# A change to a kernel

A Trainium2 kernel in raw Bass. Each change is traced through the code before it is run; then its result is given, and at the end why.

## The inputs

From the reference program:

~~~python
kernel_name = 'mk_conv_preact_d1_conv_nchw128_r2_c775bd'
_drawn_inputs = setup_inputs
def setup_inputs(seed: int=0):
    np.random.seed(seed)
    _w = jnp.asarray
    def _rec_inputs():
        import jax
        import jax.numpy as jnp
        _gk = jax.random.key(seed)
        x = -0.0002091 + 1 * jax.random.normal(jax.random.fold_in(_gk, 1), (32, 64, 56, 56), jnp.float32)
        return x
    x = _rec_inputs()
    def _L0_conv_setup():
        import jax, jax.numpy as jnp
        import numpy as np
        from jax import lax
        BN_EPS = 1e-05
        W_BITS = 8
        def quantize_weight(w, bits):
            qmax = 2.0 ** (bits - 1) - 1.0
            scale = jnp.max(jnp.abs(w)) / qmax
            wq = jnp.round(w / scale) * scale
            return w + lax.stop_gradient(wq - w)
        def conv3x3(x, w, b):
            y = lax.conv_general_dilated(x, w, window_strides=(1, 1), padding=((1, 1), (1, 1)), dimension_numbers=('NCHW', 'OIHW', 'NCHW'))
            return y + b[None, :, None, None]
        def batchnorm(x, gamma, beta):
            mu = jnp.mean(x, axis=(0, 2, 3), keepdims=True)
            var = jnp.var(x, axis=(0, 2, 3), keepdims=True)
            xhat = (x - mu) * lax.rsqrt(var + BN_EPS)
            return gamma[None, :, None, None] * xhat + beta[None, :, None, None]
        key = jax.random.key(seed)
        ks = jax.random.split(key, 5)
        N, C, H, W = (32, 64, 56, 56)
        x = jax.random.normal(ks[0], (N, C, H, W), dtype=jnp.float32)
        w1 = jax.random.normal(ks[1], (C, C, 3, 3), dtype=jnp.float32) * 0.05
        b1 = jax.random.normal(ks[2], (C,), dtype=jnp.float32) * 0.01
        w2 = jax.random.normal(ks[3], (C, C, 3, 3), dtype=jnp.float32) * 0.05
        b2 = jax.random.normal(ks[4], (C,), dtype=jnp.float32) * 0.01
        return {'x': x, 'w1': w1, 'b1': b1, 'gamma1': jnp.ones((C,), jnp.float32), 'beta1': jnp.zeros((C,), jnp.float32), 'w2': w2, 'b2': b2, 'gamma2': jnp.ones((C,), jnp.float32), 'beta2': jnp.zeros((C,), jnp.float32)}
    _L0_conv_all = _L0_conv_setup()
    _L0_conv_in = {k: v for k, v in _L0_conv_all.items() if k in ('w1', 'b1', 'gamma1', 'beta1', 'w2', 'b2', 'gamma2', 'beta2')}
    del _L0_conv_all
    return {'x': x, 'L0_conv_w1': _L0_conv_in['w1'], 'L0_conv_b1': _L0_conv_in['b1'], 'L0_conv_gamma1': _L0_conv_in['gamma1'], 'L0_conv_beta1': _L0_conv_in['beta1'], 'L0_conv_w2': _L0_conv_in['w2'], 'L0_conv_b2': _L0_conv_in['b2'], 'L0_conv_gamma2': _L0_conv_in['gamma2'], 'L0_conv_beta2': _L0_conv_in['beta2']}
def setup_inputs(seed=0):
    import zlib
    import numpy as np
    out = dict(_drawn_inputs(seed))
    spreads = {'L0_conv_gamma1': (1.0, 0.2),
     'L0_conv_beta1': (0.0, 0.1),
     'L0_conv_gamma2': (1.0, 0.2),
     'L0_conv_beta2': (0.0, 0.1)}
    factors = {}
    for name, (base, spread) in spreads.items():
        noise = np.random.default_rng([zlib.crc32(name.encode()), seed]).standard_normal(out[name].shape)
        drawn = base * np.exp(spread * noise) if base else spread * noise
        out[name] = jnp.asarray(drawn.astype(out[name].dtype))
    for name, factor in factors.items():
        out[name] = (out[name] * factor).astype(out[name].dtype)
    return out
~~~

## The kernel

This version passes the check below. Parts that the changes do not touch are left out, as marked.

~~~python
from contextlib import ExitStack
import concourse.bass as bass
from concourse import mybir
F32 = mybir.dt.float32
F16 = mybir.dt.float16
BF16 = mybir.dt.bfloat16
U32 = mybir.dt.uint32
ALU = mybir.AluOpType
ACT = mybir.ActivationFunctionType
AX = mybir.AxisListType
P = 128
GN_EPS = 1e-5
# ... lines 13 to 17 left out
BN_SCALE = 64.0
def conv_block_kernel(nc, x, w1, b1, g1, be1, w2, b2, g2, be2, out):
    NIMG, C, H, W = x.shape
    assert C == 64 and H == 56 and W == 56 and NIMG == 32
# ... lines 22 to 29 stand in the diff
    NT = C * 9
    RES = 13
    SPILL = NP - RES
    LEAD = 2
    NJ = 2
    NPC = 5
    BUF = (0, 1, 2, 1)
# ... lines 37 to 51 stand in the diff
    UNITS2 += [(RELOADED[2], KEPT[3]), (RELOADED[0], RELOADED[1])]
    VALUES2 = [SOURCE[NP - 1], *(u[0] for u in UNITS2[:6]), KEPT[3]]
    ORDER3 = [NT4 - 1, *range(NT4 - 1)]
    SUM_BUFFERS = [*(((PASSING, a), (SOURCE[NP - 2], a)) for a in range(2)), *(((UNITS2[k][1], 0), (UNITS2[k][1], 1)) for k in range(3))]
# ... lines 56 to 66 left out
    BN_GROUPS = ((12, 23, 24), (12, 24, 31, 32), (12, 24, 31, 32))
    assert sorted([*SUMMED, *BN_ORDER]) == [(t, q) for t in range(NP) for q in range(NQ)]
    ACT_MADE2 = list(range(3, NP, 2))
    SPILL_AT = (6, 8, 10)
    LOAD_BEHIND = {0: (5,), 1: (6,), 2: (7, 8), 3: (9, 10), 4: (11,), 5: (12,)}
    with ExitStack() as ctx:
        def sb(name, shape, dt):
            return ctx.enter_context(nc.sbuf_tensor(name, shape, dt))
        def psum(name, shape, dt):
# ... lines 76 to 92 stand in the diff
        identf = part(C)[0:C]
        identb = part(C // 2).bitcast(BF16)[0:C]
        wabsb = part(P)[0:C]
        par_rows = part(P)[0:32]
        par_gos = [slots[0:6, RES - 2, h * P:h * P + P] for h in range(2)]
        ones = part(P)
        idx = part(32)
        idxt = part(32)
        eye = part(32)
        neg_half = part(1)
# ... lines 103 to 111 stand in the diff
        wstat = sb("wstat", [P, 4], F32)
        qscale = sb("qscale", [P, 2], F32)
        evac_scale = sb("evac_scale", [P, 2], F32)
        pow2 = sb("pow2", [P, 2], F32)
        pabs = sb("pabs", [P, 2], F32)
        warm = sb("warm", [P, 1], F32)
        gn_tup = sb("gn_tup", [P, 2, NGN, 6], F32)
# ... lines 119 to 131 left out
        conv_ps = psum("conv_ps", [P, 3, 2, 512], F32)
        stat_ps = psum("stat_ps", [P, 512], F32)
        wt_ps = psum("wt_ps", [P, 2 * 512], BF16)
# ... lines 135 to 151 left out
        wmat_ready = sem("wmat_ready")
# ... lines 153 to 164 left out
        act_ready = sem("act_ready")
        direct_act = [sem(f"direct_act{n}") for n in (1, 2)]
        hi_ready = [sem(f"hi_ready{n}") for n in (1, 2)]
        lo_ready = [sem(f"lo_ready{n}") for n in (1, 2)]
        round_done = [sem(f"round_done{n}") for n in (1, 2)]
        evacuated = [sem(f"evacuated{n}") for n in (1, 2)]
# ... lines 171 to 174 left out
        bn_step = [sem(f"bn_step{z}") for z in range(3)]
        bn_sums = [sem(f"bn_sums{z}") for z in range(3)]
        bn_combined = [sem(f"bn_combined{z}") for z in range(3)]
        bn_chain = [sem(f"bn_chain{z}") for z in range(3)]
# ... lines 179 to 190 stand in the diff
        skip_loaded = sem("skip_loaded")
        skip_scaled = sem("skip_scaled")
        go_averages = sem("go_averages")
# ... lines 194 to 201 left out
        A1, B1 = bn_w[:, 0, 8:9], bn_w[:, 0, 9:10]
        def gn_s(t):
            return gn_all[:, 0, t % 2 * NT4 + t // 2:t % 2 * NT4 + t // 2 + 1]
        def gn_b(t):
# ... lines 206 to 252 stand in the diff
        def go_rows(t, k, a, h):
            i = 2 * PAIR2[2 * k]
            return t[i:i + 4].rearrange("j (c h) y w -> h (j c) (y w)", h=2)[h][:, a * HALF:(a + 1) * HALF]
        def sum_item(v):
            if v < NP:
                y, xs = SUM_BUFFERS[v % NB]
                return 0, ORDER3[v // 2], v % 2, granule(y), granule(xs)
# ... lines 260 to 263 left out
        def _(sp):
            for n in range(NGN):
                cols = slice(n * GN_CHUNK, (n + 1) * GN_CHUNK)
                sp.dma_start(slots[:, 0, cols], pair_view(x, 0)[:, cols]).then_inc(x0_loaded[n], 16)
            def load_in_quarters(t):
                n = PIX // 4
                for k in range(4):
                    sp.dma_start(slots[:, t, k * n:(k + 1) * n], pair_view(x, t)[:, k * n:(k + 1) * n]).then_inc(x_loaded[t], 16)
            for t in range(1, 4):
                load_in_quarters(t)
# ... lines 274 to 286 stand in the diff
                    load_in_quarters(later)
                if t in SPILL_AT:
                    n = SPILL_AT.index(t)
                    sp.wait_ge(bn_seen[0], BN_ORDER.index((n, NQ - 1)) + 1)
                    sp.dma_start(y1_spill[n], slots[:, n]).then_inc(y1_spilled[n], 16)
                if t - 1 in SPILL_AT:
# ... lines 293 to 331 stand in the diff
            def load_last_input(k):
                sp.dma_start(granule(X_LAST[k]), go_rows(x, ORDER2[k // 2], k % 2, 1)).then_inc(x_last_loaded[k], 16)
            def store_sum(v):
                h, k, a, y, _ = sum_item(v)
                semaphore = sums_stored[v % NB] if v < NP else out_stored
                w = HALF // PARTS[v]
                for n in range(PARTS[v]):
                    sp.wait_ge(out_ready, FIRST[v] + n + 1)
                    sp.dma_start(go_rows(out, k, a, h)[:, n * w:(n + 1) * w], y[:, n * w:(n + 1) * w]).then_inc(semaphore, 16)
            def sum_stored(v):
                sp.wait_ge(sums_stored[v % NB], 16 * (v // NB + 1))
            sp.wait_ge(gn_coef_ready, NP)
            for h in range(2):
                for b in range(2):
                    for r in range(2):
# ... lines 347 to 372 stand in the diff
            load_sum_input(2)
            load_sum_values(2)
            for v in range(NP):
# ... lines 376 to 411 left out
        def _(pool):
# ... lines 413 to 441 left out
            STEPS = 7
            for t in range(NJ, NP):
                m = t % 2
                base = STEPS * (t - NJ)
# ... lines 446 to 470 left out
            for a in range(4):
                rows = slice(32 * a, 32 * a + 32)
                for h in range(2):
                    made, cols = C * h + 32 * (a % 2), C * h + 32 * (1 - a % 2)
                    nc.gpsimd.tensor_copy(bn_avg[rows, cols:cols + 32], bn_avg[rows, made:made + 32]).then_inc(go_averages, 1)
                    pool.wait_ge(go_averages, 2 * a + h + 1)
        @block.scalar
        def _(sc):
            sc.dma_start(wraw[0], w1.rearrange("o i a b -> o (i a b)")).then_inc(weights_loaded[0], 16)
            for r, v in enumerate((b1, g1, be1, b2, g2, be2)):
                sc.dma_start(par_rows[r:r + 1].rearrange("r (h c) -> r h c", h=2),
                             v.rearrange("(r c) -> r c", r=1).unsqueeze(1).to_broadcast([1, 2, C])).then_inc(params_loaded, 16)
            sc.dma_start(wraw[1], w2.rearrange("o i a b -> o (i a b)")).then_inc(weights_loaded[1], 16)
            def hi_whole(t):
                sc.wait_ge(gn_coef_ready, t + 1)
                nc.scalar.activation(hi_of(t)[:, 0:PIX], slot_of(t)[:, 0:PIX], ACT.Identity, bias=gn_b(t),
                                     scale=gn_s(t)).then_inc(hi_ready[0], NQ)
# ... lines 488 to 531 stand in the diff
                    total = ysums[:, 0, n:n + 1]
                if (t, q) == (NP - 1, NQ - 1):
                    nc.scalar.activation(dst[:, 1], src[:, 1], ACT.Identity, bias=bias, scale=scale).then_inc(half_taken, 1)
                    sc.wait_ge(half_seen, 1)
                    dst, src = dst[:, 0], src[:, 0]
                nc.scalar.activation(dst, src, ACT.Identity, bias=bias, scale=scale, accum_out=total).then_inc(evacuated[0], 1)
            def evacuate2(n):
                k, q, h = n // NQ % NT4, n % NQ, n // (NQ * NT4)
                sc.wait_ge(round_done[1], n + 1)
                if n == 0:
                    sc.wait_ge(lo_ready[1], 2 * NQ)
# ... lines 543 to 549 stand in the diff
                    n = SUMMED.index((t, q))
                    if n >= 2:
                        sc.wait_ge(squared, n - 1)
                    nc.scalar.activation(squares[n % 2], conv_ps[:, BUF[q], :, 0:CH], ACT.Square, bias=par[:, 0:1],
                                         scale=evac_scale[:, 0:1], accum_out=ysums[:, 1, n:n + 1]).then_inc(squared, 1)
            def weight_round(n):
                sc.wait_ge(inverse_ready, n + 1)
                nc.scalar.activation(wraw[n], wraw[n], ACT.Identity, bias=pos_round,
                                     scale=wstat[0:C, n + 2:n + 3]).then_inc(rounded, 1)
            def weight_quantise(n, first, stop):
                if first == 0:
                    sc.wait_ge(rounded, n + 1)
                nc.scalar.activation(wq[n][:, first:stop], wraw[n].rearrange("o (i t) -> o t i", t=9)[:, first:stop], ACT.Identity,
                                     bias=neg_round).then_inc(quantised, 1)
            def gn_sqrt(t):
                sc.wait_ge(gn_var_ready, t + 1)
# ... lines 566 to 632 left out
            def sum_affine(v):
                h, k, a, y, _ = sum_item(v)
                m = PAIR2[2 * k] // 2
                if v < NP and v >= 2:
                    sc.wait_ge(values_loaded[v % NB], 16 * (v // NB + (1 if v % NB >= 2 else 0)))
                w = HALF // PARTS[v]
                for n in range(PARTS[v]):
                    nc.scalar.activation(y[:, n * w:(n + 1) * w], y[:, n * w:(n + 1) * w], ACT.Identity,
                                         bias=skip[h][:, 1, m:m + 1], scale=bn_w[:, 1 + h, 8:9]).then_inc(u_ready, 1)
            bn_sqrt(0)
            sc.wait_ge(bn_coef_ready[0], 1)
            sc.wait_ge(evac_scale_ready, 2)
# ... lines 645 to 648 left out
            evacuate2(1)
            hi2_whole(2)
            evacuate2(2)
# ... lines 652 to 665 stand in the diff
                evacuate2(NQ * k + 2)
            evacuate2(NQ * NT4 - 1)
            for s in range(2 * NT4):
                n = NQ * NT4 + 2 * s
# ... lines 670 to 672 left out
                if s == 3:
                    sc.wait_ge(bn_coef_ready[1], 1)
# ... lines 675 to 680 left out
            sc.wait_ge(bn_coef_ready[2], 1)
# ... lines 682 to 684 left out
        def _(dve):
# ... lines 686 to 717 left out
            def power_of_two():
# ... lines 719 to 726 left out
                setup_step(nc.vector.tensor_scalar(bn_affine[:, 0, 1:2], par[:, 2:3], pow2[:, 1:2], None, ALU.mult))
                for h in range(2):
                    setup_step(nc.vector.tensor_scalar(bn_affine[:, 1 + h, 0:1], par[:, 10 + 6 * h:11 + 6 * h], 0.5, None, ALU.mult))
                    setup_step(nc.vector.tensor_copy(bn_affine[:, 1 + h, 1:2], par[:, 11 + 6 * h:12 + 6 * h]))
            def conv1_matrix():
                dve.wait_ge(transposed, 1)
# ... lines 733 to 740 stand in the diff
                    if t >= 1:
                        dve.wait_ge(x_loaded[t], 64 if t < RES else 16)
                    if t >= 2:
                        dve.wait_ge(gn_aggregated, t - 1)
                for n in range(first, stop):
                    if t == 0:
                        dve.wait_ge(x0_loaded[n], 16)
                    ins = nc.vector.bn_stats(gn_tup[:, m, n, :], slots[:, t % RES, n * GN_CHUNK:(n + 1) * GN_CHUNK])
                if stop == NGN:
                    ins.then_inc(gn_tuples, 1)
# ... lines 751 to 758 left out
            def gn_variance(t):
# ... lines 760 to 765 left out
                nc.vector.tensor_scalar(tmp(2), gn_sum[:, m, 1:2], tmp(1), 2 * GN_EPS, ALU.add, ALU.add).then_inc(gn_var_ready, 1)
            def gn_coefficients(t):
# ... lines 768 to 773 left out
                gn_step(nc.vector.tensor_tensor(gn_s(t), tmp(5), tmp(3), ALU.mult))
                nc.vector.tensor_scalar(gn_b(t), gn_s(t), gn_sum[:, m, 0:1], -0.5, ALU.mult,
                                        ALU.mult).then_inc(gn_coef_ready, 1)
            acted = [0, 0]
            def apart(t, j):
                return t < 2 and j == 0
# ... lines 780 to 832 stand in the diff
            def bn_tuples(z, rows, ins=None):
                n = taken[z]
                g = sum(n >= stop for stop in BN_GROUPS[z])
                first = BN_GROUPS[z][g - 1] if g else 0
                if n == first and g:
                    dve.wait_ge(bn_sums[z], g)
                last = z == 0 and n + 1 == BN_GROUPS[0][-1]
                for s in range(2):
                    if last and s == 1:
                        ins.then_inc(half_seen, 1)
                        dve.wait_ge(half_taken, 1)
                    ins = nc.vector.bn_stats(bn_tup[:, 2 * (n - first) + s, :], rows[s])
                ins.then_inc(bn_seen[z], 1)
# ... lines 846 to 851 stand in the diff
                    if (t, q) == (NP - 1, NQ - 1):
                        dve.wait_ge(round_done[0], NQ * t + q + 1)
                        dve.wait_ge(evac_scale_ready, 1)
# ... lines 855 to 865 stand in the diff
                dve.wait_ge(bn_seen[z], stop)
                step(nc.vector.bn_aggr(bn_mv[:, :], bn_tup[:, 0:2 * (stop - first), :].rearrange("p a b -> p (a b)")))
                if raw:
                    scale = evac_scale[:, 0:1]
                    nc.vector.tensor_scalar(mean, mean, scale, par[:, 0:1], ALU.mult, ALU.add)
                    step(nc.vector.tensor_scalar(second, second, scale, scale, ALU.mult, ALU.mult))
                ins = nc.vector.scalar_tensor_tensor(out=second, in0=mean, scalar=mean, in1=second, op0=ALU.mult, op1=ALU.add)
                if stop == BN_GROUPS[z][-1]:
                    ins.then_inc(bn_sums[z], 1)
                    return
                step(ins)
                nc.vector.scalar_tensor_tensor(out=bn_acc[z][:, :], in0=bn_mv[:, :], scalar=float(stop - first),
                                               in1=bn_acc[z][:, :], op0=ALU.mult, op1=ALU.add).then_inc(bn_sums[z], 1)
                dve.wait_ge(bn_sums[z], BN_GROUPS[z].index(stop) + 1)
            def bn_add_summed():
                step = bn_steps[0]
                dve.wait_ge(evacuated[0], NQ * (NP - 1) + 1)
# ... lines 883 to 1028 left out
        def _(pe):
# ... lines 1030 to 1036 left out
            def weight_transposes(n):
                for tap in range(9):
                    if tap in (0, 5):
                        pe.wait_ge(quantised, 2 * n + (1 if tap == 0 else 2))
                    for h in range(2):
                        mm = nc.tensor.transpose(wt_ps[C * h:C * h + C, tap * C:tap * C + C], wq[n][:, tap, :], identb)
                mm.then_inc(transposed, 1)
# ... lines 1044 to 1058 stand in the diff
                for q in range(NQ):
                    if q == 3:
                        pe.wait_ge(evacuated[0], t * NQ + 2)
                    elif t >= 1:
                        pe.wait_ge(evacuated[0], t * NQ + (-3, 0, -1)[q])
# ... lines 1064 to 1066 left out
                    for part, ready in ((hi_all, hi_ready), (lo_all, lo_ready)):
# ... lines 1068 to 1071 left out
                        for n in range(9):
                            for a in range(2):
                                for b in range(2):
                                    mm = one_tile(t, n, part, q, a, b, n == 8 and part is lo_all)
# ... lines 1076 to 1100 stand in the diff
                        pe.wait_ge(evacuated[1], n - 2)
                    for low, ready in ((0, hi_ready), (1, lo_ready)):
                        if h == 0 and k == 0:
# ... lines 1104 to 1124 stand in the diff
            pe.wait_ge(ident_made, 1)
            pe.wait_ge(consts_set, 7)
            spread_absmax(0)
# ... lines 1128 to 1132 left out
            for h in range(2):
                mm = nc.tensor.transpose(params_ps[:, 6 + 6 * h:12 + 6 * h], par_gos[h], identf[0:6, 0:6])
            mm.then_inc(params_spread, 1)
            weight_transposes(0)
            keep_warm(1, 2)
            pe.wait_ge(wmat_ready, 1)
# ... lines 1139 to 1155 left out
            pe.wait_ge(evacuated[0], NQ * NP - 3)
            pe.wait_ge(squared, len(SUMMED))
            pe.wait_ge(wmat_ready, 2)
            keep_warm(1, 16)
            bn_combine(0)
# ... lines 1161 to 1182 stand in the diff
def kernel(**inputs):
    import numpy as _np
    import concourse.bacc as _bacc
    from concourse import mybir as _mybir
# ... lines 1187 to 1198 left out
~~~

## The check

Each version is built for the chip and then run in the instruction-level simulator with its race detector on. The run must end, and the outputs must be finite and agree with the reference within bounds. A version can fail by a data race, a semaphore race, a deadlock, NaN or inf, wrong values, a read of memory that it has not written, or a refusal by the build. The simulator fills memory that was never written with NaN and refuses most reads of bytes that still belong to an earlier tile.

## Change 1, to the kernel above

~~~diff
--- before.py
+++ after.py
@@ -22,8 +22,6 @@
     NP = NIMG // 2
     PIX = H * W
     J = H // 2
-    KB = J + 1
-    AREA = 2 * KB * W
     RB = 7
     CH = RB * W
     NQ = J // RB
@@ -37,15 +35,12 @@
     GN_CHUNK = 8 * W
     NGN = PIX // GN_CHUNK
     NT4 = NP // 2
-    GRAIN = AREA // 2
     HALF = PIX // 2
     PAIR2 = [*range(4, NP), *range(4)]
     SOURCE = [*((t + 4) % RES for t in range(RES - 1)), RES, RES + 1, 4, SPILL]
     KEPT = [RES, RES + 1, *SOURCE[:NP - 2]]
     assert KEPT[2] == SOURCE[NP - 2]
     PASSING = NP - 1
-    UNSTACKED = 2
-    MOVED = [32 * (t // 2 - UNSTACKED + 1) for t in range(NP)]
     ORDER2 = [*range(2, NT4), 1, 0]
     UNITS2 = [*((KEPT[2 * k], KEPT[2 * k + 1]) for k in ORDER2[:6])]
     RELOADED = {2: UNITS2[3][1], 0: UNITS2[4][1], 1: UNITS2[5][1]}
@@ -76,17 +71,17 @@
             return ctx.enter_context(nc.psum_tensor(name, shape, dt))
         def sem(name):
             return ctx.enter_context(nc.semaphore(name))
-        y1_spill = nc.dram_tensor("y1_spill", [SPILL, P, AREA], F32, kind="Internal").ap()
-        parts_spill = nc.dram_tensor("parts_spill", [SPILL, P, 2, AREA], F16, kind="Internal").ap()
+        y1_spill = nc.dram_tensor("y1_spill", [SPILL, P, PIX], F32, kind="Internal").ap()
+        parts_spill = nc.dram_tensor("parts_spill", [SPILL, P, 2, PIX], F16, kind="Internal").ap()
         y2_spill = nc.dram_tensor("y2_spill", [NT4 - 1, P, 2, HALF], F32, kind="Internal").ap()
-        slots = sb("slots", [P, RES, AREA], F32)
-        split = sb("split", [P, 2, 2, AREA], F16)
-        xa = sb("xa", [P, AREA], F32)
+        slots = sb("slots", [P, RES, PIX], F32)
+        split = sb("split", [P, 2, 2, PIX], F16)
+        xa = sb("xa", [P, PIX], F32)
         used = 0
         def part(n):
             nonlocal used
             used += n
-            assert used <= AREA
+            assert used <= PIX
             return xa[:, used - n:used]
         wraw = [part(NT)[0:C], part(NT)[0:C]]
         wq = [part(NT // 2).bitcast(BF16)[0:C].rearrange("o (t i) -> o t i", t=9) for _ in range(2)]
@@ -103,9 +98,9 @@
         pos_round = part(1)[0:C]
         ysums = part(2 * len(SUMMED)).rearrange("p (k n) -> p k n", k=2)
         ytotal = part(2)
-        squares = [part(CH).bitcast(BF16).rearrange("p (s m) -> p s m", s=2) for _ in range(2)]
         neg_round = part(1)[0:C]
-        wmat = [sb(f"wmat{n}", [P, 9, C], BF16) for n in (1, 2)]
+        wmat = [sb("wmat1", [P, 9, C], BF16), sb("wmat2", [P, 12, C], BF16)]
+        squares = [sb(f"squares{n}", [P, 2, CH], BF16)[:, :, :] for n in range(2)]
         bn_avg = sb("bn_avg", [P, P], F32)
         par = sb("par", [P, 18], F32)
         wabs = sb("wabs", [P, 2], F32)
@@ -179,12 +174,9 @@
         bn_var_ready = [sem(f"bn_var_ready{z}") for z in range(3)]
         bn_sd_ready = [sem(f"bn_sd_ready{z}") for z in range(3)]
         bn_coef_ready = [sem(f"bn_coef_ready{z}") for z in range(3)]
-        halo_done = sem("halo_done")
         y1_spilled = [sem(f"y1_spilled{n}") for n in range(SPILL)]
         y1_loaded = [sem(f"y1_loaded{n}") for n in range(SPILL)]
         act2_ready = sem("act2_ready")
-        upper_moved = [sem(f"upper_moved{n}") for n in range(2)]
-        stacked = [sem(f"stacked{n}") for n in range(2)]
         parts_spilled = [sem(f"parts_spilled{n}") for n in range(SPILL)]
         parts_loaded = [sem(f"parts_loaded{n}") for n in range(SPILL)]
         values_stored = [sem(f"values_stored{n}") for n in range(2)]
@@ -206,47 +198,42 @@
             return gn_all[:, 1, t % 2 * NT4 + t // 2:t % 2 * NT4 + t // 2 + 1]
         def pair_view(t, i):
             return t[2 * i:2 * i + 2].rearrange("n c h w -> (n c) (h w)")
-        def piece(ap, j):
-            flat = lambda a: a.rearrange("p s r w -> p s (r w)")
-            v = ap[:, 0:2 * (J - 1) * W].rearrange("p (s r w) -> p s r w", s=2, w=W)
-            first, stop = ((0, 10), (10, 17), (17, 24), (24, J - 1))[j]
-            return [flat(v[:, :, first:stop])] + ([ap[:, 2 * (J - 1) * W:PIX]] if j == 3 else [])
-        def piece2(ap, j):
-            v = ap.rearrange("p (s r w) -> p s r w", s=2, w=W)
-            first, stop = ((0, 9), (9, 16), (16, 23), (23, KB))[j]
-            return [v[:, :, first:stop].rearrange("p s r w -> p s (r w)")]
+        def piece(ap, ph, j):
+            first, stop = (((0, 15), (15, 29), (29, 43), (43, H)), ((0, 16), (16, 30), (30, 44), (44, H)))[ph][j]
+            return ap[:, first * W:stop * W]
         def granule(place):
             u, g = place
             if u < RES:
-                return slots[:, u, g * GRAIN:g * GRAIN + HALF]
+                return slots[:, u, g * HALF:(g + 1) * HALF]
             if u < NP - 1:
-                return split[:, u - RES, g].bitcast(F32)[:, 0:HALF]
-            return xa[:, g * GRAIN:g * GRAIN + HALF]
+                return split[:, u - RES, g].bitcast(F32)
+            return xa[:, g * HALF:(g + 1) * HALF]
         def parts_at(place):
             u, g = place
             if u < RES:
-                return slots[:, u].bitcast(F16)[:, g * AREA:(g + 1) * AREA]
+                return slots[:, u].bitcast(F16)[:, g * PIX:(g + 1) * PIX]
             return split[:, u - RES, g]
+        def unit_at(u):
+            if u < RES:
+                return slots[:, u]
+            return split[:, u - RES].rearrange("p h a -> p (h a)").bitcast(F32) if u < NP - 1 else xa[:, :]
         def source_of(t):
-            u = SOURCE[t]
-            return slots[:, u] if u < RES else split[:, u - RES].rearrange("p h a -> p (h a)").bitcast(F32)
+            return unit_at(SOURCE[t])
         def slot_of(t):
             return slots[:, t % RES]
         def hi_of(t):
             return split[:, t % 2, 0]
         def lo_of(t):
             return split[:, t % 2, 1]
-        def round_rows(t, q):
-            return slot_of(t).rearrange("p (s m) -> p s m", s=2)[:, :, W + q * CH:W + (q + 1) * CH]
-        def unit_values(u):
-            if u < RES:
-                return slots[:, u].rearrange("p (a m) -> p a m", a=2)[:, :, 0:HALF]
-            if u < NP - 1:
-                return split[:, u - RES].bitcast(F32)[:, :, 0:HALF]
-            return xa[:, :].rearrange("p (a m) -> p a m", a=2)[:, :, 0:HALF]
+        def round_of(ap, q):
+            return ap[:, 2 * q * CH:2 * (q + 1) * CH]
+        def by_parity(ap):
+            return ap.rearrange("p (r s w) -> p s r w", s=2, w=W)
+        def bank_rows(ap):
+            return ap.rearrange("p s (r w) -> p s r w", w=W)
         def round_values(n):
             k, q = n // NQ, n % NQ
-            return unit_values(PASSING if k < NT4 else VALUES2[k - NT4])[:, :, q * CH:(q + 1) * CH]
+            return round_of(unit_at(PASSING if k < NT4 else VALUES2[k - NT4]), q)
         spread_ps = stat_ps[:, 0:C]
         params_ps = stat_ps[:, C:C + 18]
         combined_ps = stat_ps[:, CH + 8:CH + 10]
@@ -274,13 +261,7 @@
             sp.wait_ge(round_done[0], 1)
             load_in_quarters(4)
             for t in range(NP):
-                s = t % RES
-                v = slots[:, s].rearrange("p (s r w) -> p s r w", s=2, w=W)
                 sp.wait_ge(evacuated[0], NQ * (t + 1))
-                if t >= 1:
-                    sp.wait_ge(halo_done, 32 * t)
-                sp.dma_start(v[C:P, :, 0, :], v[0:C, :, J, :]).then_inc(halo_done, 16)
-                sp.dma_start(v[0:C, :, 0, :], v[C:P, :, 1, :]).then_inc(halo_done, 16)
                 for later in LOAD_BEHIND.get(t, ()):
                     if later == RES - 1:
                         sp.wait_ge(lo_ready[0], NQ + 1)
@@ -293,39 +274,28 @@
                     n = SPILL_AT.index(t - 1)
                     sp.wait_ge(y1_spilled[n], 16)
                     sp.dma_start(slots[:, n, 0:PIX], pair_view(x, RES + n)).then_inc(x_loaded[RES + n], 16)
-            def move_lower(t):
+            def spill_parts(t):
                 sp.wait_ge(lo_ready[1], NQ * (t + 1))
-                sp.wait_ge(upper_moved[t % 2], MOVED[t] // 2)
-                for g in range(2):
-                    sp.dma_start(parts_at((KEPT[t], g))[C:P], parts_at((SOURCE[t], 0))[C * g:C * g + C]).then_inc(stacked[t % 2], 16)
-            def spill_parts(t):
-                if t < 2:
-                    for g in range(2):
-                        for low in range(2):
-                            sp.dma_start(parts_spill[t, C * low:C * low + C, g],
-                                         split[C * g:C * g + C, t, low]).then_inc(parts_spilled[t], 16)
-                else:
-                    unit = slots[:, KEPT[t]].bitcast(F16).rearrange("p (h a) -> p h a", h=2)
-                    sp.dma_start(parts_spill[t], unit).then_inc(parts_spilled[t], 64)
+                u = KEPT[t]
+                unit = slots[:, u].bitcast(F16).rearrange("p (h a) -> p h a", h=2) if u < RES else split[:, u - RES]
+                sp.dma_start(parts_spill[t], unit).then_inc(parts_spilled[t], 16)
             def reload_source(n):
-                sp.wait_ge(parts_spilled[n], 64)
+                sp.wait_ge(parts_spilled[n], 16)
                 sp.wait_ge(round_done[1], NQ * (n // 2 + 1))
                 sp.dma_start(source_of(RES - 1 + n), y1_spill[n]).then_inc(y1_loaded[n], 16)
-            def store_values(k, d):
-                cols = slice(2 * CH * d, 2 * CH * (d + 1))
-                sp.wait_ge(evacuated[1], NQ * k + 2 * d + 2)
-                sp.dma_start(y2_spill[k][:, :, cols], unit_values(PASSING)[:, :, cols]).then_inc(values_stored[d], 16)
+            def store_values(k, a):
+                sp.wait_ge(evacuated[1], NQ * k + 2 * a + 2)
+                sp.dma_start(y2_spill[k, :, a], granule((PASSING, a))).then_inc(values_stored[a], 16)
             def load_sum_input(v):
                 sp.dma_start(granule(SUM_BUFFERS[v % NB][1]), go_rows(x, ORDER3[v // 2], v % 2, 0)).then_inc(x3_loaded[v % NB], 16)
             def load_sum_values(v):
                 k = ORDER3[v // 2]
-                for d in range(2):
-                    sp.wait_ge(values_stored[d], 16 * (k + 1))
+                sp.wait_ge(values_stored[v % 2], 16 * (k + 1))
                 sp.dma_start(granule(SUM_BUFFERS[v % NB][0]), y2_spill[k, :, v % 2]).then_inc(values_loaded[v % NB], 16)
             def go_done(k):
                 sp.wait_ge(round_done[1], NQ * (NT4 + k + 1))
             def load_parts(t):
-                sp.wait_ge(parts_spilled[t], 64)
+                sp.wait_ge(parts_spilled[t], 16)
                 u = RELOADED[t]
                 unit = slots[:, u].bitcast(F16).rearrange("p (h a) -> p h a", h=2) if u < RES else split[:, u - RES]
                 sp.dma_start(unit, parts_spill[t]).then_inc(parts_loaded[t], 16)
@@ -347,26 +317,14 @@
                         j = 2 * r + b
                         sp.dma_start(skip[h][32 * j:32 * j + 32],
                                      gn_all[C * b + h:C * b + C:2, :, NT4 * r:NT4 * (r + 1)]).then_inc(skip_loaded, 16)
-            for k in range(NT4):
-                for t in (2 * k + 2, 2 * k + 3):
-                    if 2 * UNSTACKED <= t < NP:
-                        move_lower(t)
-                    if t % 2 == 0 and k > 0:
-                        store_values(k - 1, 1)
-                if k == 1:
-                    spill_parts(0)
-                if k == 2:
-                    reload_source(0)
-                    spill_parts(1)
-                if k == 3:
-                    reload_source(1)
-                    spill_parts(2)
-                if k == 4:
-                    reload_source(2)
-                if k < NT4 - 1:
-                    store_values(k, 0)
-            for a in range(2):
-                sp.wait_ge(stacked[a], MOVED[NP - 2 + a])
+            for t in range(SPILL):
+                spill_parts(t)
+            for k in range(NT4 - 1):
+                store_values(k, 0)
+                store_values(k, 1)
+                for n in ((0, 1), (2,))[k] if k < 2 else ():
+                    reload_source(n)
+            sp.wait_ge(lo_ready[1], NQ * (NP - 1))
             load_sum_input(0)
             load_sum_input(1)
             go_done(0)
@@ -488,44 +446,35 @@
             def hi_piece(t, j):
                 if j == 0:
                     sc.wait_ge(gn_coef_ready, t + 1)
-                for h, a in zip(piece(hi_of(t), j), piece(slot_of(t), j)):
-                    ins = nc.scalar.activation(h, a, ACT.Identity, bias=gn_b(t), scale=gn_s(t))
-                ins.then_inc(hi_ready[0], 1)
+                nc.scalar.activation(piece(hi_of(t), 0, j), piece(slot_of(t), 0, j), ACT.Identity, bias=gn_b(t),
+                                     scale=gn_s(t)).then_inc(hi_ready[0], 1)
             def source_there(t):
                 if RES - 1 <= t < NP - 1:
                     sc.wait_ge(y1_loaded[t - (RES - 1)], 16)
                 else:
-                    sc.wait_ge(halo_done, 32 * (PAIR2[t] + 1))
+                    sc.wait_ge(evacuated[0], NQ * (PAIR2[t] + 1))
             def hi2_whole(t):
                 source_there(t)
-                if t - 2 < 2 * UNSTACKED:
-                    sc.wait_ge(lo_ready[1], NQ * max(t - 1, 2))
-                else:
-                    sc.wait_ge(stacked[t % 2], MOVED[t - 2])
+                sc.wait_ge(lo_ready[1], NQ * max(t - 1, 2))
                 nc.scalar.activation(parts_at((KEPT[t], 0)), source_of(t), ACT.Relu, bias=B1, scale=A1).then_inc(hi_ready[1], NQ)
-            def move_upper(t):
-                sc.wait_ge(hi_ready[1], NQ * (t + 1))
-                sc.dma_start(parts_at((KEPT[t], 1))[0:C], parts_at((KEPT[t], 0))[C:P]).then_inc(upper_moved[t % 2], 16)
             def hi2_piece(t, j):
                 if j == 0:
                     source_there(t)
-                for h, a in zip(piece2(parts_at((KEPT[t], 0)), j), piece2(source_of(t), j)):
-                    ins = nc.scalar.activation(h, a, ACT.Relu, bias=B1, scale=A1)
-                ins.then_inc(hi_ready[1], 1)
+                nc.scalar.activation(piece(parts_at((KEPT[t], 0)), 1, j), piece(source_of(t), 1, j), ACT.Relu, bias=B1,
+                                     scale=A1).then_inc(hi_ready[1], 1)
             def act2_whole(t):
                 sc.wait_ge(hi_ready[1], NQ * (t + 1))
                 nc.scalar.activation(source_of(t), source_of(t), ACT.Relu, bias=B1, scale=A1).then_inc(act2_ready, 1)
             def hi_and_act(t, j):
                 hi_piece(t, j)
-                for a in piece(slot_of(t), j):
-                    ins = nc.scalar.activation(a, a, ACT.Identity, bias=gn_b(t), scale=gn_s(t))
-                ins.then_inc(act_ready, 1)
+                a = piece(slot_of(t), 0, j)
+                nc.scalar.activation(a, a, ACT.Identity, bias=gn_b(t), scale=gn_s(t)).then_inc(act_ready, 1)
             def act_whole(t):
                 a = slot_of(t)[:, 0:PIX]
                 nc.scalar.activation(a, a, ACT.Identity, bias=gn_b(t), scale=gn_s(t)).then_inc(act_ready, 1)
             def evacuate(t, q):
                 sc.wait_ge(round_done[0], NQ * t + q + 1)
-                dst, src, total = round_rows(t, q), conv_ps[:, BUF[q], :, 0:CH], None
+                dst, src, total = by_parity(round_of(slot_of(t), q)), bank_rows(conv_ps[:, BUF[q], :, 0:CH]), None
                 bias, scale = par[:, 0:1], evac_scale[:, 0:1]
                 if (t, q) in SUMMED:
                     n = SUMMED.index((t, q))
@@ -543,7 +492,7 @@
                 if h == 0 and k >= 1:
                     sc.wait_ge(values_stored[q // 2], 16 * k)
                     sc.wait_ge(bn_seen[1], n - NQ + 1)
-                nc.scalar.activation(round_values(n), conv_ps[:, n % 3, :, 0:CH], ACT.Identity, bias=par[:, 9 + 6 * h:10 + 6 * h],
+                nc.scalar.activation(by_parity(round_values(n)), bank_rows(conv_ps[:, n % 3, :, 0:CH]), ACT.Identity, bias=par[:, 9 + 6 * h:10 + 6 * h],
                                      scale=evac_scale[:, 1:2]).then_inc(evacuated[1], 1)
             def sum_squares(t, q):
                 if (t, q) in SUMMED:
@@ -652,14 +601,11 @@
             hi2_whole(3)
             act2_whole(3)
             hi2_whole(4)
-            move_upper(4)
             for k in range(1, NT4):
                 evacuate2(NQ * k - 1)
                 for t in (2 * k + 3, 2 * k + 4):
                     if t < NP:
                         hi2_whole(t)
-                        if t >= 2 * UNSTACKED:
-                            move_upper(t)
                     if t % 2 and t < NP:
                         act2_whole(t)
                     evacuate2(NQ * k + (0 if t % 2 else 1))
@@ -733,8 +679,11 @@
                 nc.vector.tensor_copy(wmat[0][:, :, :].rearrange("p t o -> p (t o)"), wt_ps[:, 0:NT]).then_inc(wmat_ready, 1)
             def conv2_matrix():
                 dve.wait_ge(transposed, 2)
-                nc.vector.tensor_scalar(wmat[1][:, :, :].rearrange("p t (h c) -> p t h c", h=2),
-                                        wt_ps[:, 0:NT].rearrange("p (t c h) -> p t h c", t=9, h=2), pow2[:, 0:1], None, ALU.mult).then_inc(wmat_ready, 1)
+                for half, first in ((slice(0, C), 3), (slice(C, P), 0)):
+                    ins = nc.vector.tensor_scalar(wmat[1][half, first:first + 9, :].rearrange("p t (h c) -> p t h c", h=2),
+                                                  wt_ps[half, 0:NT].rearrange("p (t c h) -> p t h c", t=9, h=2), pow2[half, 0:1], None,
+                                                  ALU.mult)
+                ins.then_inc(wmat_ready, 1)
             def gn_stats(t, first=0, stop=NGN):
                 m = t % 2
                 if first == 0:
@@ -780,53 +729,47 @@
             def area_of(t, j):
                 return slots[:, RES - 1] if apart(t, j) else slot_of(t)
             def act(t, j=None):
-                views = lambda ap: [ap[:, 0:PIX]] if j is None else piece(ap, j)
+                view = lambda ap: ap if j is None else piece(ap, 0, j)
                 if apart(t, j):
                     dve.wait_ge(gn_coef_ready, t + 1)
                 else:
                     dve.wait_ge(hi_ready[0], NQ * t + (NQ if j is None else j + 1))
-                for a, s in zip(views(area_of(t, j)), views(slot_of(t))):
-                    ins = nc.vector.tensor_scalar(a, s, gn_s(t), gn_b(t), ALU.mult, ALU.add)
-                ins.then_inc(direct_act[0], 1)
+                nc.vector.tensor_scalar(view(area_of(t, j)), view(slot_of(t)), gn_s(t), gn_b(t), ALU.mult,
+                                        ALU.add).then_inc(direct_act[0], 1)
                 acted[0] += 1
             def lo(t, j=None):
-                views = lambda ap: [ap[:, 0:PIX]] if j is None else piece(ap, j)
+                view = lambda ap: ap if j is None else piece(ap, 0, j)
                 dve.wait_ge(hi_ready[0], NQ * t + (NQ if j is None else j + 1))
                 made = (t, j) if (t, j) in ACT_MADE else (t, None)
                 if made in ACT_MADE:
                     dve.wait_ge(act_ready, ACT_MADE.index(made) + 1)
                 else:
                     dve.wait_ge(direct_act[0], acted[0])
-                for a, h, l in zip(views(area_of(t, j)), views(hi_of(t)), views(lo_of(t))):
-                    ins = nc.vector.tensor_tensor(l, a, h, ALU.subtract)
-                ins.then_inc(lo_ready[0], NQ if j is None else 1)
+                nc.vector.tensor_tensor(view(lo_of(t)), view(area_of(t, j)), view(hi_of(t)),
+                                        ALU.subtract).then_inc(lo_ready[0], NQ if j is None else 1)
             def act_and_lo(t, j=None):
                 act(t, j)
                 lo(t, j)
             def area2_of(t):
                 return xa[:, :] if t == 0 else source_of(t)
             def act2(t, j=None):
-                views = lambda ap: [ap] if j is None else piece2(ap, j)
+                view = lambda ap: ap if j is None else piece(ap, 1, j)
                 if t > 0:
                     dve.wait_ge(hi_ready[1], NQ * (t + 1) if j is None else 2 * j + t + 1)
-                for a, s in zip(views(area2_of(t)), views(source_of(t))):
-                    ins = nc.vector.tensor_scalar(a, s, A1, B1, ALU.mult, ALU.add)
-                ins.then_inc(direct_act[1], 1)
+                nc.vector.tensor_scalar(view(area2_of(t)), view(source_of(t)), A1, B1, ALU.mult, ALU.add).then_inc(direct_act[1], 1)
                 acted[1] += 1
-            def lo2_at(t):
-                return parts_at((KEPT[t], 1) if t < 2 * UNSTACKED else (SOURCE[t], 0))
             def lo2(t, j=None):
-                views = lambda ap: [ap] if j is None else piece2(ap, j)
+                view = lambda ap: ap if j is None else piece(ap, 1, j)
                 dve.wait_ge(hi_ready[1], NQ * (t + 1) if j is None else 2 * j + t + 1)
                 if t in ACT_MADE2:
                     dve.wait_ge(act2_ready, ACT_MADE2.index(t) + 1)
                 else:
                     dve.wait_ge(direct_act[1], acted[1])
-                for a, h, l in zip(views(area2_of(t)), views(parts_at((KEPT[t], 0))), views(lo2_at(t))):
-                    if t in ACT_MADE2:
-                        ins = nc.vector.tensor_tensor(l, a, h, ALU.subtract)
-                    else:
-                        ins = nc.vector.scalar_tensor_tensor(out=l, in0=a, scalar=0.0, in1=h, op0=ALU.max, op1=ALU.subtract)
+                a, h, l = view(area2_of(t)), view(parts_at((KEPT[t], 0))), view(parts_at((KEPT[t], 1)))
+                if t in ACT_MADE2:
+                    ins = nc.vector.tensor_tensor(l, a, h, ALU.subtract)
+                else:
+                    ins = nc.vector.scalar_tensor_tensor(out=l, in0=a, scalar=0.0, in1=h, op0=ALU.max, op1=ALU.subtract)
                 ins.then_inc(lo_ready[1], NQ if j is None else 1)
             bn_steps = [chain(s) for s in bn_step]
             taken = [0, 0, 0]
@@ -846,6 +789,8 @@
                 taken[z] += 1
                 if n + 1 == BN_GROUPS[z][g]:
                     bn_accumulate(z, first, n + 1, last)
+            def halves_of(ap):
+                return [ap[:, s * CH:(s + 1) * CH] for s in range(2)]
             def bn_stats(*rounds):
                 for t, q in rounds:
                     assert BN_ORDER[taken[0]] == (t, q)
@@ -855,11 +800,11 @@
                         rows = [conv_ps[:, BUF[q], s, 0:CH] for s in range(2)]
                     else:
                         dve.wait_ge(evacuated[0], NQ * t + q + 1)
-                        rows = [round_rows(t, q)[:, s] for s in range(2)]
+                        rows = halves_of(round_of(slot_of(t), q))
                     bn_tuples(0, rows)
             def bn_stats2(n):
                 dve.wait_ge(evacuated[1], n + 1)
-                bn_tuples(1 + n // (NQ * NT4), [round_values(n)[:, a] for a in range(2)])
+                bn_tuples(1 + n // (NQ * NT4), halves_of(round_values(n)))
             def bn_accumulate(z, first, stop, raw):
                 step = bn_steps[z]
                 mean, second = bn_mv[:, 0:1], bn_mv[:, 1:2]
@@ -1044,15 +989,14 @@
             TAPS = ((1, 1), (1, 0), (1, 2), (0, 1), (0, 0), (0, 2), (2, 1), (2, 0), (2, 2))
             def one_tile(t, n, part, q, a, b, last):
                 ky, kx = TAPS[n]
-                src = part[C * a:C * a + C, t % 2]
+                rows = part[C * a:C * a + C, t % 2].rearrange("p (r w) -> p r w", w=W)
                 bank = conv_ps[C * b:C * b + C, BUF[q], a, 0:CH].rearrange("p (r w) -> p r w", w=W)
                 w0, w1 = max(0, 1 - kx), min(W, W + 1 - kx)
-                lhs = wmat[0][C * a:C * a + C, ky * 3 + kx, :]
                 r0 = 1 if b == 0 and q == 0 and ky == 0 else 0
                 r1 = RB - 1 if b == 1 and q == NQ - 1 and ky == 2 else RB
-                rows = src[:, 0:PIX].rearrange("p (r w) -> p r w", w=W)
-                top = J * b + RB * q + ky - 1
-                return nc.tensor.matmul(bank[:, r0:r1, w0:w1], lhs, rows[:, top + r0:top + r1, w0 + kx - 1:w1 + kx - 1],
+                top = 2 * RB * q + b + ky - 1
+                return nc.tensor.matmul(bank[:, r0:r1, w0:w1], wmat[0][C * a:C * a + C, ky * 3 + kx, :],
+                                        rows[:, top + 2 * r0:top + 2 * r1 - 1:2, w0 + kx - 1:w1 + kx - 1],
                                         start=n == 0 and part is hi_all, stop=last)
             hi_all, lo_all = split[:, :, 0], split[:, :, 1]
             def conv(t, pieced=False, after=None):
@@ -1076,25 +1020,16 @@
                     mm.then_inc(round_done[0], 1)
                     if after and q in after:
                         after[q]()
-            def eighth(h, n, part, low, q, a, r, b, buf, last):
-                return tap_on_tile(part[C * a:C * a + C], wmat[1][C * a:C * a + C], h, n, q, a, r, b, buf, n == 0 and not low, last)
-            def quarter(h, n, plane, q, a, r, b, buf, last):
-                return tap_on_tile(plane, wmat[1], h, n, q, a, r, b, buf, n == 0, last)
-            def tap_on_tile(source, weights, h, n, q, a, r, b, buf, first, last):
-                ky, kx = TAPS[n]
-                j = 2 * r + b
-                bank = conv_ps[32 * j:32 * j + 32, buf, a, 0:CH].rearrange("p (r w) -> p r w", w=W)
+            def parity_tile(h, kx, taps, place, b, q, e, j, buf, first, last):
+                first_row, base, rows_of = ((0, 6, slice(0, P)), (0, 3, slice(0, P)), (-1, 0, slice(C, P)), (1, 9, slice(0, C)))[2 * taps + e]
+                rows = by_parity(parts_at(place)[rows_of])[:, b]
+                bank = conv_ps[32 * j:32 * j + 32, buf, e, 0:CH].rearrange("p (r w) -> p r w", w=W)
                 w0, w1 = max(0, 1 - kx), min(W, W + 1 - kx)
-                lhs = weights[:, ky * 3 + kx, 32 * h:32 * h + 32]
-                rows = source.rearrange("p (s r w) -> p s r w", s=2, w=W)[:, b]
-                top = RB * q + ky
-                r0 = 1 if a == 0 and q == 0 and ky == 0 else 0
-                r1 = RB - 1 if q == NQ - 1 and ky == 2 else RB
-                if a == 0 and q == NQ - 1 and ky == 2:
-                    nc.tensor.matmul(bank[:, RB - 1, w0:w1], lhs, rows[:, 0, w0 + kx - 1:w1 + kx - 1], start=False, stop=False)
-                return nc.tensor.matmul(bank[:, r0:r1, w0:w1], lhs, rows[:, top + r0:top + r1, w0 + kx - 1:w1 + kx - 1],
-                                        start=first, stop=last)
-            def go_unstacked(h, k, units):
+                top = RB * q + first_row
+                r0, r1 = max(0, -top), min(RB, J - top)
+                return nc.tensor.matmul(bank[:, r0:r1, w0:w1], wmat[1][rows_of, base + kx, 32 * h:32 * h + 32],
+                                        rows[:, top + r0:top + r1, w0 + kx - 1:w1 + kx - 1], start=first, stop=last)
+            def go(h, k, units, after=None):
                 for q in range(NQ):
                     n = NQ * (NT4 * h + k) + q
                     if n >= 3:
@@ -1104,21 +1039,12 @@
                             pe.wait_ge(ready[1], 2 * (q + 1))
                         elif h == 0 and q == 0:
                             pe.wait_ge(ready[1], 2 * NQ * (k + 1))
-                        for tap in range(9):
-                            for a in range(2):
-                                for r in range(2):
-                                    for b in range(2):
-                                        mm = eighth(h, tap, parts_at((units[r], low)), low, q, a, r, b, n % 3, tap == 8 and low == 1)
-                    mm.then_inc(round_done[1], 1)
-            def go(h, k, units, after=None):
-                for q in range(NQ):
-                    n = NQ * (NT4 * h + k) + q
-                    pe.wait_ge(evacuated[1], n - 2)
-                    for a in range(2):
-                        for tap in range(9):
-                            for r in range(2):
-                                for b in range(2):
-                                    mm = quarter(h, tap, parts_at((units[r], a)), q, a, r, b, n % 3, tap == 8)
+                        for kx in (1, 0, 2):
+                            for taps in range(2):
+                                for e in range(2):
+                                    for j in range(4):
+                                        mm = parity_tile(h, kx, taps, (units[j // 2], low), j % 2, q, e, j, n % 3,
+                                                         low == 0 and kx == 1 and taps == 0, low == 1 and kx == 2 and taps == 1)
                     mm.then_inc(round_done[1], 1)
                     if after and q in after:
                         after[q]()
@@ -1161,22 +1087,13 @@
             keep_warm(1, 18)
             pe.wait_ge(evacuated[0], NQ * NP)
             for k in range(NT4):
-                units = (KEPT[2 * k], KEPT[2 * k + 1])
-                if k < UNSTACKED:
-                    go_unstacked(0, k, units)
-                else:
-                    for r in range(2):
-                        pe.wait_ge(stacked[r], MOVED[2 * k + r])
-                    go(0, k, units)
+                go(0, k, (KEPT[2 * k], KEPT[2 * k + 1]))
             go(1, 0, UNITS2[0], {1: lambda: bn_combine(1)})
             for k in range(1, NT4):
                 for t in RELOADED:
                     if RELOADED[t] in UNITS2[k] and ORDER2[k] == t // 2:
                         pe.wait_ge(parts_loaded[t], 16)
-                if ORDER2[k] == 1:
-                    go_unstacked(1, k, UNITS2[k])
-                else:
-                    go(1, k, UNITS2[k])
+                go(1, k, UNITS2[k])
             bn_combine(2)
 _INS = ['x', 'L0_conv_w1', 'L0_conv_b1', 'L0_conv_gamma1', 'L0_conv_beta1',
         'L0_conv_w2', 'L0_conv_b2', 'L0_conv_gamma2', 'L0_conv_beta2']
~~~

### Trace

1. The hunks in order.
   - Constants: `KB`, `AREA`, `GRAIN`, `UNSTACKED` and `MOVED` go.
   - Buffers: `slots`, `split`, `xa` and the DRAM spills shrink from 3248 to 3136 columns; `squares` leaves `xa`; `wmat[1]` gets 12 taps.
   - Semaphores: `halo_done`, `upper_moved` and `stacked` go.
   - Views: `piece` takes a phase; `unit_at`, `round_of`, `by_parity` and `bank_rows` are new.
   - SP: halo copies and `move_lower` go; `spill_parts`, `store_values` and their loop are rewritten.
   - ACT: `move_upper` goes; `source_there`, `hi2_whole` and the evacuations change.
   - DVE: `conv2_matrix`, `act`, `lo`, `act2`, `lo2` and the statistics rows change.
   - PE: `one_tile` works by row parity; `parity_tile` and a single `go` replace five functions.

2. Space. The columns saved are 112*4*14 bytes for `slots` and `xa` plus 112*2*4 for `split`, 7168 bytes. Added are 2*2*392*2 = 3136 for `squares` and 384 for `wmat[1]`, so total use falls. In `xa`, the printed parts come to about 2300 columns plus `2 * len(SUMMED)`, and at most 64 rounds exist, so the sum stays under 3136.

3. Conv1 geometry. Output partition half b is now row parity and bank a the image. `top = 2 * RB * q + b + ky - 1` with step 2: for q=0, b=0, ky=0, `top` is -1 and r0=1, giving rows 1 to 11, six rows. For q=3, b=1, ky=2, `top` is 44 and r1=6, giving rows 44 to 54, six rows. Both fit the output slice.

4. Does evacuating round q overwrite input still needed by `lo`? It writes rows 14q to 14q+13 of the slot. Phase 0 pieces end at 15, 29, 43 and 56, and round q reads up to row 14q+14. Pieces 0 to q together therefore cover both the reads and the overwritten rows. The conv wait lines are left out, but the piece counts keep their meaning.

5. Conv2 taps. Unit columns are (row pair, image, w), with partitions by parity. For an even output row (e=0), `taps=0` uses base 6: the lower half, stored from index 3, gives ky=1, and the upper half gives ky=2, both at row R. `taps=1` gives the upper half at row R-1 with ky=0. For e=1, base 3 gives lower ky=0 and upper ky=1; base 9 gives lower ky=2 at R+1. All nine taps are right. The corners that `conv2_matrix` does not write, lower 0:3 and upper 9:12, are never read by `parity_tile`.

6. Start flags. The start matmul is `low == 0 and kx == 1 and taps == 0`, whose `first_row` is 0, so all 7 rows and 56 columns are covered. Each (e, j) has its own bank and 32-partition quadrant, so a clear touches only its own group, as the Trainium skill's PSUM page describes the zero region. No partial sum is lost.

7. `conv2_matrix` issues two `tensor_scalar` writes and increments after the second. The ScalarE and VectorE queues are strict FIFO by the skill's PSUM page; the two writes are to disjoint halves and both are on that one queue. Nothing here fails on the printed lines.

8. Conv2 unit reuse. `KEPT[t]` equals `SOURCE[t-2]` for t≥2. `hi2_whole(t)` waits for `lo_ready[1]` at `NQ * max(t - 1, 2)`. For t=2 the value is 8, not 4; for t=4 it is 12; for t=14 it is 52, meaning `lo2(12)` is done. The `max` shows that units 0 and 1 must both be counted before unit 0 is known complete.

9. The piece order for units 0 and 1 follows from the waits. `lo2` waits for `hi_ready[1]` at `2 * j + t + 1`: unit 0 piece 0 is 1, unit 1 piece 0 is 2, unit 0 piece 1 is 3. `go` at k=0 waits for `2 * (q + 1)` before using piece q of both units. So increments alternate: after 4, each unit has pieces 0 and 1 only; unit 0's piece 3 is increment 7.

10. Does the new spill respect that? The loop is `for t in range(SPILL): spill_parts(t)`, and `spill_parts` opens with `sp.wait_ge(lo_ready[1], NQ * (t + 1))`. For t=0 this is 4. It then reads `split[:, u - RES]` with u = KEPT[0] = 13, so all of `split[:, 0]`, both hi and lo, 3136 columns each. At count 4, columns from row 30 on (pieces 2 and 3) may still be unwritten, and the count does not prove them written: hi by ACT with `piece(parts_at((KEPT[t], 0)), 1, j)`, lo by DVE with `lo2`.

11. Could another SP wait close it? Before the loop SP has `sp.wait_ge(gn_coef_ready, NP)` and the `skip` loads, neither tied to conv2's pieces. In the old code `spill_parts(0)` came at k=1 after `move_lower(4)`, which waited for `lo_ready[1]` at 20; that wait left with `move_lower`. So the DMA read of `split[:, 0]` is unordered with the writes of increments 5 and 7. Unit 1 waits for 8 and unit 2 for 12, both sufficient.

12. Consequence of the read in values: `split` can still hold conv1's old parts there, so the bytes are written but may be stale, and `load_parts(0)` would later bring them back for the second half. The unordered access comes before that.

13. Remaining waits. `store_values(k, a)` waits for `NQ * k + 2 * a + 2`, and granule a is columns 1568a, exactly rounds 2a and 2a+1. `evacuate2` waits for `values_stored[q // 2]` at 16k, matching. `reload_source(0)` and `(1)` follow evacuation 4 and need `round_done[1]` 4; `(2)` needs 8, reached after k=1. `hi2_whole(2)` precedes any evacuation that needs a store, so `spill_parts(2)` does not stall the chain. No cycle shows.

14. Weighing. Layout, taps and capacity hold. The fault is the moved `spill_parts(0)`, whose threshold of 4 treats interleaved pieces of two units as one whole unit. The missing order exists on every schedule, so the race detector should report SP's DMA read of `split[:, 0]` against ACT's or DVE's later pieces, before wrong values can be compared. Forecast: a data race.

Verdict before the run: it fails with a data race (chance of passing: 5 in 100).

### Result

The version failed with a data race.

~~~text
RaceCondition: Single-core race (core 0)
READ(split) without proper synchronization with prior op WRITE(split) which is Activation instruction #167, but this READ is only synchronized with Activation instructions through #166. The current op is SDMA packets on HWDGE queue of SP (qSPDynamicHW) engines 0,1,2,3,4,5,6,7,8,9,10,11,12,13,14,15 (#69 on engine 0).
Prior Instruction I-949 : ACT Activation out=[dt.float16@split_set+1680:[[12544, 128], [1, 784]]] in=[dt.float32@slots_set+14224:[[40768, 128], [1, 784]], dt.float32@bn_w_set+9:[[30, 128], [1, 1]], dt.float32@bn_w_set+8:[[30, 128], [1, 1]], 0] func=ActivationFunctionType.Relu  update:S[hi_ready2]++1
Current Instruction I-147 :  SP DMACopy wait:S[lo_ready2]>=4 out=[dt.float16@parts_spill_set:[[6272, 128], [1, 6272]]] in=[dt.float16@split_set:[[12544, 128], [1, 6272]]] queue=qSPDynamicHW mode=Copy oob_is_err=True cce_op=AluOpType.bypass single_packet=False ant_dge_precooked=True  update:S[parts_spilled0]+=16
~~~

## Trying a fix

Step 10 found this: SP's I-147 waits for `lo_ready2` >= 4 and reads `split`, while ACT's I-949, #167, writes 784 columns from 1680, unit 0's piece 2. The repair must count both interleaved units, 8, at `spill_parts`; `max` supplies that as in `hi2_whole`.

~~~diff
--- before.py
+++ after.py
@@ -276,5 +276,5 @@
                     sp.dma_start(slots[:, n, 0:PIX], pair_view(x, RES + n)).then_inc(x_loaded[RES + n], 16)
             def spill_parts(t):
-                sp.wait_ge(lo_ready[1], NQ * (t + 1))
+                sp.wait_ge(lo_ready[1], NQ * max(t + 1, 2))
                 u = KEPT[t]
                 unit = slots[:, u].bitcast(F16).rearrange("p (h a) -> p h a", h=2) if u < RES else split[:, u - RES]
~~~

At 8 every `lo2` piece of units 0 and 1 is written, and each waited for its hi piece, so the spill reads finished parts. Unit 2 keeps 12. Reaching 8 needs no store by SP, so no cycle appears. Source reloads still wait for the spills. The remaining risk is a later fault in the new parity layout or in the left-out lines on sum buffers and reloads, which the early stop hid; the printed geometry and counts hold. Chance of passing: 83 in 100.

The patched version passed the check.

The run confirms that a wait of 8 removes the race, and that the new layout agrees with the reference in the simulator; it was not run on a chip. The patch cures the fault. If DVE calls `lo2` in the order of its waits, unit 0 is whole at 7, so its copy now also waits for unit 1's last piece. The try's sentence that the repair must count both units is then too strong: 7 would do, and 8 is the simple choice that does not depend on which unit's piece comes last. That no cycle appears rested partly on the left-out DVE calls. No other printed wait needs mending.

## Why change 1 failed

The deciding rule, from the code, is that, where each piece makes its own increment of a shared count, a wait on that count proves a unit whole only if the count cannot be reached without the increment of every piece of that unit. Before the change, `move_lower(4)` and `move_lower(5)` stood ahead of `spill_parts(0)` on SP and waited for 20 and 24. A chip is exposed too: the Trainium skill's architecture page calls unsynchronised access to the same memory a real hazard.

The trace in hindsight. The forecast was right. Steps 9 to 11 decided it and hold.

One detail of step 1 is wrong: of the DRAM spills, `y1_spill` and `parts_spill` shrink, and `y2_spill` keeps its shape. The last sentence of step 8 is too strong: by the order in step 9, unit 0 is complete at 7, before all of unit 1 is counted. Recounted were the 7168 bytes saved, the row ranges 1 to 11 and 44 to 54, the thresholds 8, 12 and 52, and the reload waits 4 and 8.

Step 14 left open whether ACT's or DVE's write would be named; the message names ACT's. Step 13's finding of no cycle rests partly on the DVE call order, which is left out. With only the wait in `spill_parts` altered, the patched version passes, which supports the closures of steps 3 to 8 and 13 in the simulator only.

To carry over. When a change moves a wait earlier or drops the stronger waits ahead of it, list which piece makes each increment of the shared semaphore. Where two units alternate pieces, take a count that covers the last piece of the unit being read; the count that covers both units is enough where no other unit's increments can come before theirs.
